# A change to a kernel

A Trainium2 kernel in raw Bass. Each change is traced through the code before it is run; then its result is given, and at the end why.

## The kernel

This version passes the check below. Parts that the changes do not touch are left out, as marked.

~~~python
import math
import concourse.bass as bass
from concourse import mybir
from contextlib import ExitStack
F32 = mybir.dt.float32
BF16 = mybir.dt.bfloat16
I32 = mybir.dt.int32
ALU = mybir.AluOpType
ACT = mybir.ActivationFunctionType
AX_X = mybir.AxisListType.X
def build(nc, ins, out):
    x_in = ins["L0_attn_x"]
    B, S, D = x_in.shape
    P = 128
    N = B * S
    NT = N // P
    TB = S // P
# ... lines 18 to 23 left out
    G = 4
# ... lines 25 to 28 left out
    E1 = ins["L1_ffn_expert_w"].shape[0]
# ... lines 30 to 32 left out
    NCTRL = ins["L1_attn_W_ctrl"].shape[1]
    sizes = [D, D // 2, D, D, D, D, H, H, D]
    OFF = [sum(sizes[:n]) for n in range(len(sizes) + 1)]
    C = N // P
    NC = S // C
    CG = 8
# ... lines 39 to 45 stand in the diff
    xs_dram = [nc.dram_tensor(f"sorted_x{l}", [NS * P, XW], F32, kind="Internal") for l in range(L)]
    y_dram = nc.dram_tensor("results", [N + NS * P, D], F32, kind="Internal")
    with ExitStack() as ctx:
        def sb(name, shape, dt=F32):
            return ctx.enter_context(nc.sbuf_tensor(name, shape, dt))
        def sem(name):
            return ctx.enter_context(nc.semaphore(name))
        PS = ctx.enter_context(nc.psum_tensor("PS", [P, 8, 512], F32))
        W1s = sb("W1s", [P, E * FF])
        W2s = sb("W2s", [P, E * FC * D])
        xres = sb("xres", [P, NT, D])
        xrow = sb("xrow", [P, NT, XW])
        xcur = xrow[:, :, 0:D]
        xT = sb("xT", [P, N])
# ... lines 60 to 67 left out
        ident = sb("ident", [P, P])
# ... lines 69 to 72 left out
        after = sb("after", [P, P])
# ... lines 74 to 92 left out
        mx = sb("mx", [P, NT])
        esum = sb("esum", [P, NT])
        wprob = sb("wprob", [P, NT])
        first = sb("first", [P, NT])
# ... lines 97 to 115 left out
        wc = sb("wc", [P, NCTRL])
        ew_raw = sb("ew_raw", [P, E1, D])
        ewT = sb("ewT", [P, E1 * D])
        ebias = ew_raw[:, 0:G, :]
        rw1 = sb("rw1", [P, E1])
        rb1 = sb("rb1", [P, E1])
# ... lines 122 to 126 left out
        ogbias = sb("ogbias", [P, D])
# ... lines 128 to 134 left out
        wo_m = sb("wo_m", [P, D])
        wo_v = sb("wo_v", [P, 2, D])
        headsel = sb("headsel", [P, H])
# ... lines 138 to 144 stand in the diff
        ab = sb("ab", [P, C, 2 * H])
        nvar = wraw[:, :, :].rearrange("p (n m) d -> p n (m d)", n=2)
        nstd = selbuf[:, :].rearrange("p (n m) -> p n m", n=2)
        pred = ex[:, :, :].rearrange("p t e -> p (t e)").rearrange("p (c h) -> p c h", h=H)
        scratch = wT[:, :, :].rearrange("p n d -> p (n d)")
        vprod = scratch[:, 0:8 * VC].rearrange("p (r i q c) -> p r i q c", r=2, i=2, q=2)
        yprod = scratch[:, 8 * VC:12 * VC].rearrange("p (r i c) -> p r i c", r=2, i=2)
        ysum = scratch[:, 12 * VC:14 * VC].rearrange("p (r c) -> p r c", r=2)
        y0 = sb("y0", [P, VC + 1, 2])
        lg1 = tcmpbuf[:, :].rearrange("p (n t e) -> p n t e", n=4, e=E1)
        sel = selbuf[:, :].rearrange("p (t e) -> p t e", t=NT)
        rev1 = rev[:, E - E1:E]
        U = 2 * S
        u = [W1s[:, n * U:(n + 1) * U] for n in range(4)] + [W2s[:, n * U:(n + 1) * U] for n in range(4)]
        pre = W1s[:, 0:3 * B * (K - 1 + S)].rearrange("p (n b t) -> p n b t", n=3, b=B)
# ... lines 160 to 166 left out
        Kc = qT[:, :].rearrange("p (t h i) -> p t h i", t=C, h=H)
        Qc = kT[:, :].rearrange("p (t h i) -> p t h i", t=C, h=H)
# ... lines 169 to 175 left out
        qeffT = u[4].rearrange("p (t c) -> p t c", t=C)
# ... lines 177 to 181 left out
        BD = W1s[:, 0:2 * U].rearrange("p (n b c m) -> p n b c m", n=2, b=B, c=CG)
        BDS = W1s[:, 2 * U:4 * U].rearrange("p (n b c m) -> p n b c m", n=2, b=B, c=CG)
        gate = u[5].rearrange("p (t d) -> p t d", d=D)
# ... lines 185 to 191 stand in the diff
        oinv = rt[:, :, :].rearrange("p t e -> p (t e)")
        oinvx = u[0]
        mT = u[1]
# ... lines 195 to 255 left out
        pd_ev = sem("pd_ev")
# ... lines 257 to 265 left out
        sel_ready = sem("sel_ready")
# ... lines 267 to 275 left out
        scan_mm = [sem(f"scan_mm{b}") for b in range(B)]
        s_ready = [sem(f"s_ready{b}") for b in range(B)]
        bds_ready = sem("bds_ready")
# ... lines 279 to 284 stand in the diff
        y0_ready = sem("y0_ready")
        v_ready = [sem(f"v_ready{r}") for r in range(2)]
        vsq_ready = sem("vsq_ready")
        vms_mm = sem("vms_mm")
        vstd_ready = sem("vstd_ready")
        vinv_ready = sem("vinv_ready")
# ... lines 291 to 293 left out
        gate_ev = sem("gate_ev")
# ... lines 295 to 322 left out
        def _(sp):
            for g in range(NG):
                sp.dma_start(xres[:, g * G:(g + 1) * G, :], x_tiles[:, g * G:(g + 1) * G, :]).then_inc(ld_x, 16)
# ... lines 326 to 364 left out
            for l in range(L):
# ... lines 366 to 382 left out
                for g in range(NG):
                    tt = slice(g * G, (g + 1) * G)
                    sp.dma_start(xcur[:, tt, :], y_tiles[:, tt, :]).then_inc(ld_tok[g], 16)
            sp.wait_ge(pads, 1)
            for t in range(G):
                sp.dma_start(ebias[32 * t:32 * t + E1, t, :], ins["L1_ffn_expert_b"][:, :]).then_inc(ld_ebias, 16)
            out_tiles = out.rearrange("b (t p) d -> p (b t) d", p=P)
            for n, g in enumerate(ORDER):
                sp.wait_ge(x3_ready, n + 1)
                sp.dma_start(out_tiles[:, g * G:(g + 1) * G, :], xres[:, g * G:(g + 1) * G, :]).then_inc(st_out, 16)
            sp.wait_ge(st_out, 16 * NG)
        @block.gpsimd
        def _(pool):
            seq = [0]
            def step(ins_):
                seq[0] += 1
                ins_.then_inc(pool_seq, 1)
                pool.wait_ge(pool_seq, seq[0])
# ... lines 401 to 431 left out
                                        base=-H * i, pattern=[[-1, H]], channel_multiplier=1))
            step(pool.tensor_scalar(headmean[:, :], headof[:, :], 1.0 / HD, None, ALU.mult))
            step(pool.memset(perm[:, :], 0.0))
# ... lines 435 to 441 stand in the diff
            for l in range(L):
                pool.wait_ge(xs_cleared[l], 16)
# ... lines 444 to 471 left out
            M4 = mpl.rearrange("p r i (c t) -> p r i c t", t=VL)
            Z3 = zneg.rearrange("p r (c t) -> p r c t", t=VL)
            def vec_step(t):
                for r in range(2):
                    seq[0] += 1
                    pool.tensor_tensor(vprod[:, r, :, :, :], M4[:, r, :, :, t].unsqueeze(2).to_broadcast([P, 2, 2, VC]),
                                       M4[:, :, :, :, t - 1], ALU.mult).then_inc(pool_seq, 1)
# ... lines 479 to 481 left out
                pool.tensor_tensor(M4[:, :, :, :, t], vprod[:, :, 0, :, :], vprod[:, :, 1, :, :],
                                   ALU.add).then_inc(pool_seq, 1)
                step(pool.tensor_tensor(ysum[:, :, :], yprod[:, :, 0, :], yprod[:, :, 1, :], ALU.add))
                o = pool.tensor_tensor(Z3[:, :, :, t], ysum[:, :, :], Z3[:, :, :, t], ALU.subtract)
                if t < VL - 1:
# ... lines 487 to 490 left out
            step(pool.tensor_scalar(Z3[:, :, :, 0], Z3[:, :, :, 0], -1.0, None, ALU.mult))
            for t in range(1, VEARLY):
                vec_step(t)
            pool.wait_ge(pd_ev, 6 + NG)
            pool.wait_ge(ab_ready, 1)
            pool.tensor_tensor(bKc, Kc, ab[:, :, H:2 * H].unsqueeze(3).to_broadcast([P, C, H, HD]),
                               ALU.mult).then_inc(bk_ready, 1)
            pool.wait_ge(pd_ev, 6 + 2 * NG)
            for t in range(C):
# ... lines 500 to 502 left out
                pool.tensor_tensor(qX[t % 2], X[(t + 1) % 2], Qc[:, t, :, :].unsqueeze(1).to_broadcast([P, 2 * HD, H, HD]),
                                   ALU.mult).then_inc(r_ready, 1)
                for v in range(VEARLY + 2 * t, min(VL, VEARLY + 2 * t + 2)):
                    vec_step(v)
            pool.wait_ge(r_ready, C)
# ... lines 508 to 521 stand in the diff
                for b in range(B):
                    pool.wait_ge(s_ready[b], CG * (g + 1) - 1)
                    c0 = b * NC + g * CG
                    pool.tensor_tensor(BDS[:, g % 2, b, :, :].rearrange("p c (j h) -> p (c j) h", h=H),
# ... lines 526 to 531 stand in the diff
            def step(ins_):
                seq[0] += 1
                ins_.then_inc(dve_seq, 1)
                dve.wait_ge(dve_seq, seq[0])
            def layernorm_stats():
                step(dve.tensor_reduce(stat[:, 0, :], xres[:, :, :], AX_X, ALU.add))
                step(dve.tensor_scalar(stat[:, 0, :], stat[:, 0, :], 1.0 / D, None, ALU.mult))
                step(dve.tensor_tensor(xcur[:, :, :], xres[:, :, :],
                                       stat[:, 0, :].unsqueeze(2).to_broadcast([P, NT, D]), ALU.subtract))
                sq = xT[:, :].rearrange("p (t d) -> p t d", t=NT)
                step(dve.tensor_tensor(sq, xcur[:, :, :], xcur[:, :, :], ALU.mult))
                step(dve.tensor_reduce(stat[:, 1, :], sq, AX_X, ALU.add))
            dve.wait_ge(ld_x, 16 * NG)
            layernorm_stats()
            dve.tensor_scalar(stat[:, 2, :], stat[:, 1, :], 1.0 / D, 1e-5, ALU.mult, ALU.add).then_inc(ln_var, 1)
            dve.wait_ge(ln_std, 1)
            step(dve.reciprocal(stat[:, 1, :], stat[:, 3, :]))
            for g in range(NG):
                tt = slice(g * G, (g + 1) * G)
                dve.tensor_tensor(xcur[:, tt, :], xcur[:, tt, :],
                                  stat[:, 1, tt].unsqueeze(2).to_broadcast([P, G, D]), ALU.mult).then_inc(layer_x, 1)
# ... lines 553 to 555 left out
            def route(l):
# ... lines 557 to 559 left out
                if l == 0:
                    dve.tensor_scalar(ldec[:, 0, :], lg[:, :, E], bd[:, 0:1], None, ALU.add).then_inc(dec_eps, 1)
# ... lines 562 to 593 left out
            def attention(b):
# ... lines 595 to 612 left out
                for g in range(TB // G):
                    dve.wait_ge(proj_mm, b * (TB // G) + g + 1)
                    tt = slice(b * TB + g * G, b * TB + (g + 1) * G)
                    dve.scalar_tensor_tensor(out=xres[:, tt, :], in0=PS[:, 6 + g, :].rearrange("p (t d) -> p t d", t=G),
                                             scalar=oscale[:, 0:1], in1=xres[:, tt, :],
                                             op0=ALU.mult, op1=ALU.add).then_inc(attn_added, 1)
            def prepare():
                dve.wait_ge(ld_l1, LD_L1)
                dve.wait_ge(consts1, 1)
                for n in range(2):
                    dve.wait_ge(pd_mm, n + 1)
                    dve.tensor_copy(ewT[:, n * 512:(n + 1) * 512], PS[:, 6 + n, :]).then_inc(pd_ev, 1)
                dve.tensor_copy(wmrow16[:, :, :], wmrow[:, :].unsqueeze(2).to_broadcast([1, HD, H])).then_inc(diag_ready, 1)
# ... lines 626 to 632 left out
                dve.tensor_copy(wmcol[:, :], PS[:, 6, 0:1]).then_inc(pd_ev, 1)
                dve.wait_ge(pd_ev, 3)
# ... lines 635 to 655 left out
            for l in range(L):
# ... lines 657 to 660 left out
                if l == 0:
                    dve.wait_ge(dec_sig, 1)
                    dve.tensor_scalar(ldec[:, 1, :], ldec[:, 1, :], 1e-8, None, ALU.add).then_inc(dec_eps, 1)
# ... lines 664 to 676 left out
            for g in range(NG):
                dve.wait_ge(ld_tok[g], 16 * L)
                tt = slice(g * G, (g + 1) * G)
                dve.wait_ge(attn_added, B * (TB // G))
                dve.tensor_tensor(xres[:, tt, :], xres[:, tt, :], xcur[:, tt, :], ALU.add).then_inc(x2_ready, 1)
            dve.wait_ge(x2_ready, NG)
            layernorm_stats()
            dve.tensor_scalar(stat[:, 2, :], stat[:, 1, :], 1.0 / D, 1e-5, ALU.mult, ALU.add).then_inc(ln_var, 1)
            dve.wait_ge(ln_std, 2)
            step(dve.reciprocal(stat[:, 1, :], stat[:, 3, :]))
            for g in range(NG):
                tt = slice(g * G, (g + 1) * G)
                dve.tensor_tensor(xcur[:, tt, :], xcur[:, tt, :],
                                  stat[:, 1, tt].unsqueeze(2).to_broadcast([P, G, D]), ALU.mult).then_inc(layer_x, 1)
# ... lines 691 to 696 left out
            dve.tensor_tensor(abraw[:, :, :], bank().rearrange("p (t h) -> p t h", t=C),
                              abbias[:, :].unsqueeze(1).to_broadcast([P, C, 2 * H]), ALU.add).then_inc(pd_ev, 1)
            dve.wait_ge(pd_ev, job[0])
# ... lines 700 to 710 left out
            def sumsq(n):
                dve.tensor_scalar(nvar[:, n, :], bank()[:, 0:C * H], 1e-12, None, ALU.add).then_inc(pd_ev, 1)
                dve.wait_ge(pd_ev, job[0])
# ... lines 714 to 733 left out
            dve.reciprocal(nvar, nstd).then_inc(nrm_rec, 1)
            dve.wait_ge(nrm_rec, 1)
            for n, dst in enumerate((Kc, Qc)):
                inv = nvar[:, n, :].rearrange("p (t h) -> p t h", t=C)
                for g in range(NG):
                    tt = slice(g * G, (g + 1) * G)
# ... lines 740 to 745 left out
                    o.then_inc(pd_ev, 1)
                    dve.wait_ge(pd_ev, job[0])
            dve.tensor_tensor(lg1[:, 0, :, :], bank()[:, 0:NT * E1].rearrange("p (t e) -> p t e", t=NT),
                              rb1[:, :].unsqueeze(1).to_broadcast([P, NT, E1]), ALU.add).then_inc(pd_ev, 1)
            dve.wait_ge(pd_ev, job[0])
            step(dve.tensor_reduce(mx[:, :], lg1[:, 0, :, :], AX_X, ALU.max))
            dve.tensor_tensor(lg1[:, 1, :, :], lg1[:, 0, :, :], mx[:, :].unsqueeze(2).to_broadcast([P, NT, E1]),
                              ALU.subtract).then_inc(sh1, 1)
            dve.wait_ge(sh1, 1)
            step(dve.scalar_tensor_tensor(out=lg1[:, 3, :, :], in0=lg1[:, 1, :, :], scalar=0.0,
                                          in1=rev1.unsqueeze(1).to_broadcast([P, NT, E1]),
                                          op0=ALU.is_ge, op1=ALU.mult))
            step(dve.tensor_reduce(first[:, :], lg1[:, 3, :, :], AX_X, ALU.max))
            step(dve.tensor_tensor(lg1[:, 0, :, :], lg1[:, 3, :, :], first[:, :].unsqueeze(2).to_broadcast([P, NT, E1]),
                                   ALU.is_equal))
            dve.wait_ge(ex1, 1)
            step(dve.tensor_reduce(esum[:, :], lg1[:, 2, :, :], AX_X, ALU.add))
            step(dve.reciprocal(wprob[:, :], esum[:, :]))
            step(dve.memset(sel[:, :, :], 0.0))
            dve.tensor_tensor(sel[:, :, 0:E1], lg1[:, 0, :, :], wprob[:, :].unsqueeze(2).to_broadcast([P, NT, E1]),
                              ALU.mult).then_inc(sel_ready, 1)
            dve.wait_ge(sel_ready, 1)
# ... lines 768 to 773 stand in the diff
                step(dve.tensor_reduce(pred[:, :, :], tmp, AX_X, ALU.add))
                step(dve.tensor_tensor(pred[:, HD:2 * HD, :], pred[:, HD:2 * HD, :],
# ... lines 776 to 786 stand in the diff
                dve.tensor_tensor(xres[:, tt, :], xres[:, tt, :], PS[:, 2 * (g % 2), :].rearrange("p (t d) -> p t d", t=G),
                                  ALU.add).then_inc(eb_ev, 1)
            dve.wait_ge(eb_ev, NG)
            dve.wait_ge(trans_ev, 2)
            for b in range(B):
                dve.tensor_tensor(BD[:, 0, b, :, :].rearrange("p c (i h) -> p c i h", h=H),
                                  PT[:, :, b * NC:b * NC + CG].rearrange("p i c -> p c i").unsqueeze(3).to_broadcast([P, CG, HD, H]),
                                  headof[:, :].unsqueeze(1).unsqueeze(1).to_broadcast([P, CG, HD, H]),
                                  ALU.mult).then_inc(bd_first, 1)
            M4 = mpl.rearrange("p r i (c t) -> p r i c t", t=VL)
# ... lines 797 to 811 stand in the diff
                    step(dve.tensor_tensor(t4, M4[:, 1, n // 2, :, :],
                                           y0[:, 0:VC, n // 2].unsqueeze(2).to_broadcast([P, VC, VL]), ALU.mult))
                elif n == 1:
# ... lines 815 to 832 stand in the diff
                dve.tensor_copy(Sall[:, b * NC + 1, :], QT[:, :, b * NC]).then_inc(s_ready[b], 1)
            for c in range(1, NC - 1):
                for b in range(B):
# ... lines 836 to 847 stand in the diff
                dve.wait_ge(s_ready[b], NC - 1)
                c0 = b * NC + g * CG
                dve.tensor_tensor(BDS[:, g % 2, b, :, :].rearrange("p c (j h) -> p (c j) h", h=H),
# ... lines 851 to 858 stand in the diff
                src = PS[:, half, :].rearrange("p (c t) -> p c t", t=C)
                cc = slice(half * (P // NG), (half + 1) * (P // NG))
                dve.tensor_tensor(oT[:, half * 512:(half + 1) * 512].rearrange("p (c t) -> p c t", t=C), src,
                                  olocT[:, :, cc].rearrange("p t c -> p c t"), ALU.add).then_inc(o_ready, 1)
            def lengths(n):
                half = ORDER[n]
                dve.wait_ge(ostd_ready, n + 1)
                dve.reciprocal(oinv[:, half * G * H:(half + 1) * G * H],
                               ostd[:, half * G * H:(half + 1) * G * H]).then_inc(oinv_ready, 1)
            def normed(n):
# ... lines 869 to 871 left out
                cols = slice(half * 512, (half + 1) * 512)
                dve.scalar_tensor_tensor(out=mT[:, cols], in0=oT[:, cols], scalar=wmcol[:, 0:1], in1=PS[:, 6 + n % 2, :],
                                         op0=ALU.mult, op1=ALU.mult).then_inc(m_ready, 1)
            def result(n):
                half = ORDER[n]
                tt = slice(half * G, (half + 1) * G)
                dve.wait_ge(out_mm, n + 1)
                dve.wait_ge(vp_ev, NG)
                dve.wait_ge(gate_ev, NG)
# ... lines 881 to 883 left out
                dve.tensor_tensor(xres[:, tt, :], xres[:, tt, :], xcur[:, tt, :], ALU.add).then_inc(x3_ready, 1)
# ... lines 885 to 901 left out
        def _(act):
            act.wait_ge(ln_var, 1)
            act.activation(stat[:, 3, :], stat[:, 2, :], ACT.Sqrt).then_inc(ln_std, 1)
            def tokens_T(l):
                for g in range(NG):
                    act.wait_ge(xt_tr, l * NG + g + 1)
                    act.activation(xT[:, g * 512:(g + 1) * 512], PS[:, g % 2, :], ACT.Copy).then_inc(xt_ready, 1)
            def qkv():
                for n in range(3 * NG):
# ... lines 911 to 917 left out
                    act.activation(dst, bank, ACT.Copy).then_inc(qkv_ready, 1)
            def attention(b):
                for j in reversed(range(TB)):
# ... lines 921 to 924 left out
                    act.activation(wdec[:, n % 2, 0:w], dist[:, S - w:S], ACT.Exp,
                                   scale=ldec[:, 2, b * TB + j:b * TB + j + 1]).then_inc(decay_w, 1)
                act.wait_ge(ret_mm, (b + 1) * TB)
                for h in range(S // 512):
                    if b:
                        act.wait_ge(proj_mm, b * (TB // G))
                    act.activation(retT[:, h * 512:(h + 1) * 512], PS[:, 4 + h, :], ACT.Copy).then_inc(ret_ev, 1)
            def tile_act(l, i, c):
# ... lines 933 to 939 left out
                if c >= 2:
# ... lines 941 to 945 left out
                    act.activation(yring[:, r, :], PS[:, 4 + c % 2, 0:D], ACT.Copy,
                                   scale=slot_w[:, r:r + 1]).then_inc(y_ev, 1)
# ... lines 948 to 968 left out
            act.activation(stat[:, 3, :], stat[:, 2, :], ACT.Sqrt).then_inc(ln_std, 1)
# ... lines 970 to 993 left out
            act.wait_ge(pd_ev, 4)
# ... lines 995 to 1002 left out
            act.activation(cosp, angp, ACT.Sin, scale=0.5).then_inc(sincos, 1)
# ... lines 1004 to 1009 left out
            act.wait_ge(pd_ev, 6)
            act.activation(nstd, nvar, ACT.Sqrt).then_inc(nrm_std, 1)
            for g in range(NG):
                evac(Vc[:, g * G:(g + 1) * G, :, :].rearrange("p t h i -> p (t h i)"), ACT.Copy)
# ... lines 1014 to 1016 left out
            evac(selT, ACT.Copy)
            def reads_evac(g):
                act.wait_ge(rT_mm, G * (g + 1))
                tt = slice(g * G, (g + 1) * G)
                act.activation(qeffT[:, tt, :].rearrange("p t c -> p (t c)"), PS[:, g % 2, :], ACT.Copy).then_inc(rT_ev, 1)
                act.activation(olocT[:, tt, :].rearrange("p t c -> p (t c)"), PS[:, 2 + g % 2, :], ACT.Copy).then_inc(rT_ev, 1)
            act.wait_ge(ab_ready, 1)
            act.wait_ge(xstate0, 1)
            for t in range(C):
                if t:
                    act.wait_ge(x_new, t)
                for h in range(H):
                    o = act.activation(aX[:, :, h, :], X[t % 2][:, :, h, :],
                                       ACT.Copy, scale=ab[:, t, h:h + 1])
                o.then_inc(ax_ready, 1)
                if t % G == 1 and t > G:
                    reads_evac(t // G - 1)
# ... lines 1034 to 1041 stand in the diff
            for n in range(2):
                trans_evac(n, PT[:, 4 * n:4 * n + 4, :].rearrange("p i c -> p (i c)"))
            for n in range(2):
# ... lines 1045 to 1049 left out
            PTb = PT.rearrange("p i (b c) -> p b c i", b=B)
            def vec_proj(half):
                act.wait_ge(vp_mm, half + 1)
                act.wait_ge(vinv_ready, 1)
                g = ORDER[half]
                for t in range(g * G, (g + 1) * G):
                    o = act.activation(vproj[:, t, :], PS[:, 1 + half % 2 * 2, t % G * D:(t % G + 1) * D],
                                       ACT.Copy, scale=vinv[:, t:t + 1])
                o.then_inc(vp_ev, 1)
            for g in range(1, NC // CG):
                if g >= 2:
                    for b in range(B):
                        act.wait_ge(scan_mm[b], CG * (g - 1) - 1)
                for h in range(H):
# ... lines 1064 to 1079 stand in the diff
            def squares(n):
                half = ORDER[n]
                act.wait_ge(o_ready, n + 1)
                act.activation(osq[:, half * 512:(half + 1) * 512], oT[:, half * 512:(half + 1) * 512],
                               ACT.Square).then_inc(osq_ready, 1)
            def roots(n):
                half = ORDER[n]
                act.wait_ge(oms_mm, n + 1)
                act.activation(ostd[:, half * G * H:(half + 1) * G * H], PS[:, 4 + n % 2, 0:G * H], ACT.Sqrt,
                               bias=eps_col[:, 0:1]).then_inc(ostd_ready, 1)
            def spread(n):
                half = ORDER[n]
                act.wait_ge(oinv_ready, n + 1)
                act.activation(oinvx[:, half * 512:(half + 1) * 512].rearrange("p (t j h) -> p t j h", j=HD, h=H),
                               oinv[:, half * G * H:(half + 1) * G * H].rearrange("p (t h) -> p t h", h=H)
                               .unsqueeze(2).to_broadcast([P, G, HD, H]), ACT.Copy).then_inc(oinvx_ready, 1)
# ... lines 1096 to 1108 left out
        def _(pe):
# ... lines 1110 to 1153 left out
            def attention(b):
# ... lines 1155 to 1181 left out
                if b:
                    pe.wait_ge(attn_added, b * (TB // G))
# ... lines 1184 to 1189 left out
            def prepare():
                pe.wait_ge(ld_l1, LD_L1)
                pe.wait_ge(pos_ready, B + 1)
# ... lines 1193 to 1197 left out
                pe.wait_ge(pd_ev, 1)
                pe.matmul(PS[:, 6, 0:1], wmrow16[0:1, :, :].rearrange("p i h -> p (i h)"), ident[0:1, 0:1],
                          start=True, stop=True).then_inc(pd_mm, 1)
                pe.wait_ge(pd_ev, 3)
            def tile_mm(l, i, c):
                k = i * R + c
                at = l * NS
                if c < NS:
                    pe.wait_ge(ld_tile[c % R], passed(l, i, c) * 16)
                    pe.transpose(PS[:, c % 2, 0:P], xring[:, c % R, 0:D], ident[:, :]).then_inc(x_tr, 1)
# ... lines 1208 to 1226 left out
            for l in range(L):
# ... lines 1228 to 1237 left out
                if l < B:
                    attention(l)
                    pe.wait_ge(attn_added, (l + 1) * (TB // G))
# ... lines 1241 to 1253 left out
            aj, dj = [0], [3]
# ... lines 1255 to 1260 left out
            def dbank():
                n = dj[0]
                dj[0] += 1
                pe.wait_ge(pd_ev, n - 1)
# ... lines 1265 to 1307 left out
            plane(OFF[2] + 1, 2)
            plane(OFF[1], 1)
# ... lines 1310 to 1322 left out
            for t in range(NT):
                m = pe.matmul(o[:, t * E1:(t + 1) * E1], xT[:, t * P:(t + 1) * P], rw1[:, :], start=True, stop=True)
            m.then_inc(pd_mm, 1)
            o = abank()
            pe.wait_ge(sel_ready, 1)
            for g in range(NG):
                m = pe.transpose(o[:, g * P:(g + 1) * P], sel[:, g * G:(g + 1) * G, :].rearrange("p t e -> p (t e)"),
# ... lines 1330 to 1345 stand in the diff
                for n in range(2):
                    for i in range(HD):
                        m = pe.matmul(PS[:, 2 * n + g % 2, (t % G) * P:(t % G + 1) * P],
                                      qX[t % 2].rearrange("p c h i -> p (c h) i")[:, n * P:(n + 1) * P, i], ident[:, :],
                                      start=(i == 0), stop=(i == HD - 1))
# ... lines 1351 to 1356 stand in the diff
                    if n < 2:
                        src = x.rearrange("p c h i -> p (c h) i")[:, 0:P, n * 4 + i]
                    else:
                        src = x[:, HD + (n - 2) * 4 + i, :, :].rearrange("p h i -> p (h i)")
                    m = pe.transpose(PS[:, 4 + n, i * P:(i + 1) * P], src, ident[:, :])
                m.then_inc(trans_mm, 1)
            def expert_bias(g):
                if g == 0:
                    pe.wait_ge(ld_ebias, 16 * G)
                    pe.wait_ge(rT_ev, 2 * (NG - 1))
                if g >= 2:
# ... lines 1368 to 1381 stand in the diff
                    pe.wait_ge(rT_ev, 2 * NG)
                    pe.wait_ge(eb_ev, NG)
                if c == NC // 2 and b == 0:
                    pe.wait_ge(vp_ev, NG)
                if c % CG == 0:
                    if g < NC // CG - 1:
                        pe.wait_ge(bds_ready, B * g + b + 1)
                    else:
                        pe.wait_ge(bds_last, b + 1)
                ch = b * NC + c
                pe.matmul(PS[:, ch // 32, (ch % 32) * C:(ch % 32 + 1) * C], BDS[:, g % 2, b, c % CG, :],
# ... lines 1393 to 1405 stand in the diff
                if n >= 2:
                    pe.wait_ge(vp_ev, n - 1)
                b = n % 2
                half = slice(b * 64, (b + 1) * 64)
                for t in range(G):
                    tb = ORDER[n] % 2 * G + t
                    for r in range(2):
                        m = pe.matmul(PS[:, 1 + 2 * b, t * D:(t + 1) * D], vT[half, r, tb * P:(tb + 1) * P], wo_v[half, r, :],
                                      start=(r == 0), stop=(r == 1))
                m.then_inc(vp_mm, 1)
# ... lines 1416 to 1418 left out
                pe.wait_ge(trans_ev, 3 + n)
                pe.matmul(PS[:, 6 + n, :], perm[:, :], QT0[:, n * 512:(n + 1) * 512],
                          start=True, stop=True).then_inc(trans_mm, 1)
# ... lines 1422 to 1429 stand in the diff
                elif c % CG == 0:
                    pe.wait_ge(bd_ready, c // CG)
                for b in range(B):
# ... lines 1433 to 1455 stand in the diff
                if n >= 2:
                    pe.wait_ge(ostd_ready, n - 1)
                for t in range(G):
                    tt = half * G + t
                    m = pe.matmul(PS[:, 4 + n % 2, t * H:(t + 1) * H], osq[:, tt * P:(tt + 1) * P], headmean[:, :],
                                  start=True, stop=True)
                m.then_inc(oms_mm, 1)
            def turn(n):
# ... lines 1464 to 1467 left out
                for t in range(G):
                    tt = half * G + t
                    m = pe.transpose(PS[:, 6 + n % 2, t * P:(t + 1) * P], oinvx[:, tt * P:(tt + 1) * P], ident[:, :])
                m.then_inc(oinv_tr, 1)
            def project(n):
                half = ORDER[n]
                pe.wait_ge(m_ready, n + 1)
                for t in range(G):
                    tt = half * G + t
# ... lines 1477 to 1517 left out
~~~

## The check

Each version is built for the chip and then run in the instruction-level simulator with its race detector on. The run must end, and the outputs must be finite and agree with the reference within bounds. A version can fail by a data race, a semaphore race, a deadlock, NaN or inf, wrong values, a read of memory that it has not written, or a refusal by the build. The simulator fills memory that was never written with NaN and refuses most reads of bytes that still belong to an earlier tile.

## Change 1, to the kernel above

~~~diff
--- before.py
+++ after.py
@@ -39,7 +39,7 @@
     VL = 32
     VC = S // VL
     ORDER = (0, 2, 1, 3)
-    VSUM, VINV = 26, 33
+    VSUM, VINV = 29, 35
     VEARLY = 8
     assert B * NC == P and B * (D // 2) == P and OFF[-1] == NCTRL
     assert D == P and (NS - PRE) % R == 0 and PRE > R
@@ -138,7 +138,7 @@
         headmean = sb("headmean", [P, H])
         headof = sb("headof", [P, H])
         perm = sb("perm", [P, P])
-        mean_col = sb("mean_col", [P, 1])
+        seqmean = sb("seqmean", [P, B])
         eps_col = sb("eps_col", [P, 1])
         ones_row = sb("ones_row", [1, P])
         abraw = sb("abraw", [P, C, 2 * H])
@@ -185,7 +185,8 @@
         vproj = u[6].rearrange("p (t d) -> p t d", d=D)
         vT = zneg
         vsq = slotbuf[:, 0:U].rearrange("p (r t) -> p r t", r=2)
-        vstd, vinv = mx, first
+        vstd, vinv = mx[:, :].rearrange("p (b t) -> p b t", b=B), first
+        scaled = u[6].rearrange("p (n e o) -> p n e o", n=2, e=E1)
         oT = u[7]
         osq = wdec[:, :, :].rearrange("p b t -> p (b t)")
         ostd = ex[:, :, :].rearrange("p t e -> p (t e)")
@@ -279,6 +280,8 @@
         corr_mm = sem("corr_mm")
         y1_mm = sem("y1_mm")
         y1_ev = sem("y1_ev")
+        ysum_mm = sem("ysum_mm")
+        ysum_ev = sem("ysum_ev")
         o_ready = sem("o_ready")
         planes_ready = sem("planes_ready")
         vec_done = sem("vec_done")
@@ -435,7 +438,9 @@
             perm3 = perm[:, :].rearrange("p (i h) -> p i h", h=H)
             step(pool.affine_select(out=perm3, in_=perm3, compare_op=ALU.not_equal, fill=1.0,
                                     base=0, pattern=[[-1, HD], [-HD, H]], channel_multiplier=1))
-            step(pool.memset(mean_col[:, :], 1.0 / D))
+            step(pool.memset(seqmean[:, :], 0.0))
+            for b in range(B):
+                step(pool.memset(seqmean[b * P // B:(b + 1) * P // B, b:b + 1], 1.0 / D))
             step(pool.memset(eps_col[:, :], 1e-6))
             pool.memset(ones_row[:, :], 1.0).then_inc(consts1, 1)
             pool.wait_ge(consts1, 1)
@@ -508,14 +513,7 @@
             step(pool.memset(Sall[:, 0:1, :], 0.0))
             pool.memset(Sall[:, NC:NC + 1, :], 0.0).then_inc(s0_ready, 1)
             pool.wait_ge(s0_ready, 1)
-            pool.wait_ge(y0_ready, 1)
             t4 = angp.rearrange("p (c t) -> p c t", t=VL)
-            for i in range(2):
-                step(pool.tensor_tensor(t4, M4[:, 0, i, :, :], y0[:, 0:VC, i].unsqueeze(2).to_broadcast([P, VC, VL]), ALU.mult))
-                o = pool.tensor_tensor(Z3[:, 0, :, :], Z3[:, 0, :, :], t4, ALU.add)
-                if i == 0:
-                    step(o)
-            o.then_inc(v_ready[0], 1)
             for g in range(NC // CG - 1):
                 if g >= 2:
                     pool.wait_ge(corr_mm, B * CG * (g - 1))
@@ -526,6 +524,16 @@
                                        Sall[:, c0:c0 + CG, :].rearrange("p c j -> p (c j)").unsqueeze(2).to_broadcast([P, CG * HD, H]),
                                        headof[:, :].unsqueeze(1).to_broadcast([P, CG * HD, H]),
                                        ALU.mult).then_inc(bds_ready, 1)
+                if g == 1 or g == 2:
+                    i = g - 1
+                    pool.wait_ge(y0_ready, 1)
+                    step(pool.tensor_tensor(t4, M4[:, 0, i, :, :],
+                                            y0[:, 0:VC, i].unsqueeze(2).to_broadcast([P, VC, VL]), ALU.mult))
+                    o = pool.tensor_tensor(Z3[:, 0, :, :], Z3[:, 0, :, :], t4, ALU.add)
+                    if i == 0:
+                        step(o)
+                    else:
+                        o.then_inc(v_ready[0], 1)
         @block.vector
         def _(dve):
             seq = [0]
@@ -768,6 +776,9 @@
             dve.wait_ge(xstate0, 1)
             dve.wait_ge(bk_ready, 1)
             dve.wait_ge(pa_ev, PA_ALL)
+            def expert_sum(t):
+                dve.wait_ge(ysum_mm, t + 1)
+                dve.tensor_tensor(xres[:, t, :], xres[:, t, :], PS[:, 6, 0:D], ALU.add).then_inc(ysum_ev, 1)
             for t in range(C):
                 x, xn = X[t % 2], X[(t + 1) % 2]
                 step(dve.tensor_tensor(tmp, x, Kc[:, t, :, :].unsqueeze(1).to_broadcast([P, 2 * HD, H, HD]), ALU.mult))
@@ -776,11 +787,16 @@
                                        Vc[:, t, :, :].rearrange("p h j -> p j h"), ALU.subtract))
                 step(dve.tensor_tensor(tmp, pred[:, :, :].unsqueeze(3).to_broadcast([P, 2 * HD, H, HD]),
                                        bKc[:, t, :, :].unsqueeze(1).to_broadcast([P, 2 * HD, H, HD]), ALU.mult))
+                if t >= 2:
+                    expert_sum(t - 2)
                 dve.wait_ge(ax_ready, t + 1)
                 if t >= 2:
                     dve.wait_ge(r_ready, t - 1)
                 dve.tensor_tensor(xn, aX, tmp, ALU.subtract).then_inc(x_new, 1)
                 dve.wait_ge(x_new, t + 1)
+            for t in range(C - 2, C):
+                expert_sum(t)
+            dve.wait_ge(ysum_ev, C)
             for g in range(NG):
                 tt = slice(g * G, (g + 1) * G)
                 dve.wait_ge(eb_mm, g + 1)
@@ -797,15 +813,16 @@
             Z3 = zneg.rearrange("p r (c t) -> p r c t", t=VL)
             dve.wait_ge(vec_done, 1)
             step(dve.memset(y0[:, 0, :], 0.0))
-            for c in range(VC):
+            def vec_start(c):
                 step(dve.scalar_tensor_tensor(out=y0[:, c + 1, :], in0=M4[:, :, 0, c, VL - 1], scalar=y0[:, c, 0:1],
                                               in1=Z3[:, :, c, VL - 1], op0=ALU.mult, op1=ALU.add))
                 o = dve.scalar_tensor_tensor(out=y0[:, c + 1, :], in0=M4[:, :, 1, c, VL - 1], scalar=y0[:, c, 1:2],
                                              in1=y0[:, c + 1, :], op0=ALU.mult, op1=ALU.add)
                 if c < VC - 1:
                     step(o)
-            o.then_inc(y0_ready, 1)
-            dve.wait_ge(y0_ready, 1)
+                else:
+                    o.then_inc(y0_ready, 1)
+                    dve.wait_ge(y0_ready, 1)
             def vec_final(n):
                 t4 = sinp.rearrange("p (c t) -> p c t", t=VL)
                 if n % 2 == 0:
@@ -815,18 +832,6 @@
                     step(dve.tensor_tensor(Z3[:, 1, :, :], Z3[:, 1, :, :], t4, ALU.add))
                 else:
                     dve.tensor_tensor(Z3[:, 1, :, :], Z3[:, 1, :, :], t4, ALU.add).then_inc(v_ready[1], 1)
-            def expert_piece(n):
-                t, e = n // E1, n % E1
-                if n % 4 == 0:
-                    dve.wait_ge(y1_mm, n // 4 + 1)
-                o = dve.scalar_tensor_tensor(out=xres[:, t, :], in0=PS[:, 6 + e // 4, e % 4 * D:(e % 4 + 1) * D],
-                                             scalar=sel[:, t, e:e + 1], in1=xres[:, t, :],
-                                             op0=ALU.mult, op1=ALU.add)
-                if n % 4 < 3:
-                    step(o)
-                else:
-                    o.then_inc(y1_ev, 1)
-                    dve.wait_ge(y1_ev, n // 4 + 1)
             dve.wait_ge(trans_ev, 6)
             dve.wait_ge(s0_ready, 1)
             for b in range(B):
@@ -836,12 +841,13 @@
                     dve.wait_ge(scan_mm[b], c)
                     dve.tensor_tensor(Sall[:, b * NC + c + 1, :], PS[:, 4 + b, 0:HD], QT[:, :, b * NC + c],
                                       ALU.add).then_inc(s_ready[b], 1)
-                    expert_piece(2 * (c - 1) + b)
-                if 2 <= c < 6:
-                    vec_final(c - 2)
+                    if 2 * (c - 1) + b < VC:
+                        vec_start(2 * (c - 1) + b)
+                if VC // 2 < c <= VC // 2 + 4:
+                    vec_final(c - VC // 2 - 1)
                 if c == VINV:
                     dve.wait_ge(vstd_ready, 1)
-                    dve.reciprocal(vinv[:, :], vstd[:, :]).then_inc(vinv_ready, 1)
+                    dve.reciprocal(vinv[:, :], mx[:, :]).then_inc(vinv_ready, 1)
             g = NC // CG - 1
             dve.wait_ge(corr_mm, B * CG * (g - 1))
             for b in range(B):
@@ -851,8 +857,6 @@
                                   Sall[:, c0:c0 + CG, :].rearrange("p c j -> p (c j)").unsqueeze(2).to_broadcast([P, CG * HD, H]),
                                   headof[:, :].unsqueeze(1).to_broadcast([P, CG * HD, H]),
                                   ALU.mult).then_inc(bds_last, 1)
-            for n in range(2 * (NC - 2), NT * E1):
-                expert_piece(n)
             def reads(n):
                 half = ORDER[n]
                 dve.wait_ge(corr_mm, B * (NC // 2 if half % 2 == 0 else NC))
@@ -1034,8 +1038,16 @@
                 if 2 <= t < 2 + NG:
                     g = t - 2
                     act.wait_ge(gate_mm, g + 1)
-                    act.activation(gate[:, g * G:(g + 1) * G, :].rearrange("p t d -> p (t d)"), PS[:, 4 + g, :],
+                    act.activation(gate[:, g * G:(g + 1) * G, :].rearrange("p t d -> p (t d)"), PS[:, 7, :],
                                    ACT.Sigmoid).then_inc(gate_ev, 1)
+                if t >= 2:
+                    act.wait_ge(ysum_mm, t - 1)
+                act.wait_ge(y1_mm, t + 1)
+                act.wait_ge(sel_ready, 1)
+                for e in range(E1):
+                    o = act.activation(scaled[:, t % 2, e, :], PS[:, 4 + e // 4, e % 4 * D:(e % 4 + 1) * D], ACT.Copy,
+                                       scale=sel[:, t, e:e + 1])
+                o.then_inc(y1_ev, 1)
             def trans_evac(n, dst):
                 act.wait_ge(trans_mm, n + 1)
                 act.activation(dst, PS[:, (4, 5, 6, 7, 6, 7)[n], :], ACT.Copy).then_inc(trans_ev, 1)
@@ -1064,16 +1076,15 @@
                     o = act.activation(BD[:, g % 2, :, :, h::H], PTb[:, :, g * CG:(g + 1) * CG, :],
                                        ACT.Copy, scale=headof[:, h:h + 1])
                 o.then_inc(bd_ready, 1)
-                if g == 3:
+                if g == 4:
                     for r in range(2):
                         act.wait_ge(v_ready[r], 1)
                         act.wait_ge(v_ready[1 - r], 1)
                         act.activation(vsq[:, r, :], vT[:, r, :], ACT.Square).then_inc(vsq_ready, 1)
-                if g == 4:
-                    for b in range(B):
-                        act.wait_ge(vms_mm, b + 1)
-                        o = act.activation(vstd[:, b * TB:(b + 1) * TB], PS[:, 1 + 2 * b, 0:TB], ACT.Sqrt, bias=eps_col[:, 0:1])
-                    o.then_inc(vstd_ready, 1)
+                if g == 5:
+                    act.wait_ge(vms_mm, 1)
+                    act.activation(vstd[:, :], PS[:, 1, 0:NT].rearrange("p (t b) -> p b t", b=B), ACT.Sqrt,
+                                   bias=eps_col[:, 0:1]).then_inc(vstd_ready, 1)
                 if g == 5 or g == 6:
                     vec_proj(2 * (g - 5))
                     vec_proj(2 * (g - 5) + 1)
@@ -1330,16 +1341,34 @@
                                  ident[:, :])
             m.then_inc(pa_mm, 1)
             pe.wait_ge(pa_ev, PA_ALL)
+            pe.wait_ge(pd_ev, dj[0])
+            def expert_sum(t):
+                pe.wait_ge(y1_ev, t + 1)
+                if t:
+                    pe.wait_ge(ysum_ev, t)
+                for e in range(E1):
+                    m = pe.matmul(PS[:, 6, 0:D], ident[:, :], scaled[:, t % 2, e, :], start=(e == 0), stop=(e == E1 - 1))
+                m.then_inc(ysum_mm, 1)
             for t in range(C):
                 g = t // G
                 if t % G == 0 and g >= 2:
                     pe.wait_ge(rT_ev, 2 * (g - 1))
+                if t:
+                    pe.wait_ge(y1_ev, t)
+                for n in range(E1 * D // 512):
+                    m = pe.matmul(PS[:, 4 + n, :], xT[:, t * P:(t + 1) * P], ewT[:, n * 512:(n + 1) * 512],
+                                  start=True, stop=True)
+                m.then_inc(y1_mm, 1)
+                if t:
+                    expert_sum(t - 1)
                 if t < NG:
+                    if t:
+                        pe.wait_ge(gate_ev, t)
                     for n in range(G):
                         tt = t * G + n
-                        pe.matmul(PS[:, 4 + t, n * D:(n + 1) * D], xT[:, tt * P:(tt + 1) * P], wc[:, OFF[8]:OFF[9]],
+                        pe.matmul(PS[:, 7, n * D:(n + 1) * D], xT[:, tt * P:(tt + 1) * P], wc[:, OFF[8]:OFF[9]],
                                   start=True, stop=False)
-                        m = pe.matmul(PS[:, 4 + t, n * D:(n + 1) * D], ones_row[0:1, :], ogbias[0:1, :],
+                        m = pe.matmul(PS[:, 7, n * D:(n + 1) * D], ones_row[0:1, :], ogbias[0:1, :],
                                       start=False, stop=True)
                     m.then_inc(gate_mm, 1)
                 pe.wait_ge(r_ready, t + 1)
@@ -1351,6 +1380,8 @@
                 m.then_inc(rT_mm, 1)
             pe.wait_ge(x_new, C)
             pe.wait_ge(gate_ev, NG)
+            expert_sum(C - 1)
+            pe.wait_ge(ysum_ev, C)
             for n in range(4):
                 for i in range(4):
                     x = X[C % 2]
@@ -1368,14 +1399,6 @@
                     pe.wait_ge(eb_ev, g - 1)
                 pe.matmul(PS[:, 2 * (g % 2), :], selT[:, g * P:(g + 1) * P], ebias.rearrange("p t o -> p (t o)"),
                           start=True, stop=True).then_inc(eb_mm, 1)
-            def expert_piece(n):
-                t, e = n // E1, n % E1
-                if n % 4 == 0 and n >= 8:
-                    pe.wait_ge(y1_ev, n // 4 - 1)
-                m = pe.matmul(PS[:, 6 + e // 4, e % 4 * D:(e % 4 + 1) * D], xT[:, t * P:(t + 1) * P],
-                              ewT[:, e * D:(e + 1) * D], start=True, stop=True)
-                if n % 4 == 3:
-                    m.then_inc(y1_mm, 1)
             def correct(b, c):
                 g = c // CG
                 if c == 0 and b == 0:
@@ -1393,13 +1416,11 @@
                           qeffT[:, :, ch], start=True, stop=True).then_inc(corr_mm, 1)
             def vec_squares():
                 pe.wait_ge(vsq_ready, 2)
-                for b in range(B):
-                    half = slice(b * 64, (b + 1) * 64)
-                    for t in range(TB):
-                        for r in range(2):
-                            m = pe.matmul(PS[:, 1 + 2 * b, t:t + 1], vsq[half, r, t * P:(t + 1) * P], mean_col[half, :],
-                                          start=(r == 0), stop=(r == 1))
-                    m.then_inc(vms_mm, 1)
+                for t in range(TB):
+                    for r in range(2):
+                        m = pe.matmul(PS[:, 1, t * B:(t + 1) * B], vsq[:, r, t * P:(t + 1) * P], seqmean[:, :],
+                                      start=(r == 0), stop=(r == 1))
+                m.then_inc(vms_mm, 1)
             def vec_proj(n):
                 if n == 0:
                     pe.wait_ge(vstd_ready, 1)
@@ -1422,8 +1443,6 @@
             expert_bias(2)
             expert_bias(3)
             pe.wait_ge(trans_ev, 6)
-            for n in range(4):
-                expert_piece(n)
             for c in range(1, NC - 1):
                 if c == 1:
                     pe.wait_ge(bd_first, B)
@@ -1433,23 +1452,19 @@
                     pe.wait_ge(s_ready[b], c)
                     pe.matmul(PS[:, 4 + b, 0:HD], BD[:, (c // CG) % 2, b, c % CG, :], Sall[:, b * NC + c, :],
                               start=True, stop=True).then_inc(scan_mm[b], 1)
-                    n = 2 * (c - 1) + b + 4
-                    if n < NT * E1:
-                        expert_piece(n)
                     if c >= 2 * CG:
                         correct(b, c - 2 * CG)
                 if c == VSUM:
                     vec_squares()
                 if VINV <= c < VINV + 2:
                     vec_proj(c - VINV)
-                if VINV + CG <= c < VINV + CG + 2:
-                    vec_proj(c - VINV - CG + 2)
+                if VINV + 5 <= c < VINV + 7:
+                    vec_proj(c - VINV - 3)
             for c in range(NC - 1 - 2 * CG, NC):
                 for b in range(B):
                     correct(b, c)
             for b in range(B):
                 pe.wait_ge(s_ready[b], NC - 1)
-            pe.wait_ge(y1_ev, NT * E1 // 4)
             def mean_squares(n):
                 half = ORDER[n]
                 pe.wait_ge(osq_ready, n + 1)
~~~

### Trace

1. Hunks in order.
- `VSUM, VINV` go from 26, 33 to 29, 35.
- `mean_col` becomes `seqmean` [P, B]; `vstd` becomes a (b t) view of `mx`; the new `scaled` aliases `u[6]`, as `vproj` does.
- New semaphores `ysum_mm`, `ysum_ev`.
- Pool: `seqmean` memsets per partition half; the `y0` correction of `Z3[:, 0]` moves into the `BDS` loop at g = 1, 2.
- DVE: `expert_sum` adds bank 6 into `xres` inside the C loop; the `y0` recurrence becomes `vec_start`, called in the scan; `vec_final` moves later; `expert_piece` is removed.
- ACT: the gate is read from bank 7; `scaled` is written from banks 4 and 5; squares move to g == 4, `vstd` to g == 5.
- PE: expert matmuls into banks 4 and 5, sum into bank 6, gate into bank 7; `vec_squares` writes bank 1 only; `vec_proj` runs at new c; the `y1_ev` wait at the end goes.

2. Sizes. `half = slice(b * 64, ...)` and `B * (D // 2) == P` give B = 2. `B * NC == P` gives NC = 64. With `C = N // P` and `NC = S // C`, and four `ORDER` groups of G = 4 tiles: NT = C = 16, S = 1024, TB = 8, VC = 32, NC // CG = 8. The old `PS[:, 6 + e // 4, ...]` and `ewT` copies of 2 × 512 give E1 = 8. U = 2048 = 2 × 8 × 128, so `scaled` fits `u[6]` exactly.

3. C loop, cycles? At trip t PE waits `y1_ev >= t`, writes banks 4 and 5, then `expert_sum(t - 1)` waits `ysum_ev >= t - 1`. DVE raises that value in `expert_sum(t - 2)` during its own trip t, after `ysum_mm >= t - 1` (PE trip t - 1) and before `ax_ready >= t + 1`. ACT trip t raises `ax_ready` after `x_new >= t`, then waits `gate_mm`, `ysum_mm >= t - 1`, `y1_mm >= t + 1`. For t = 2: DVE needs `ysum_mm >= 1` from PE trip 1, which needs `y1_ev >= 1` from ACT trip 0. For t = 15: ACT needs `y1_mm >= 16`, which needs `y1_ev >= 15` from ACT trip 14. `gate_ev >= t` for t = 1..3 is raised in ACT trip t + 1, which needs `x_new >= t + 1` from DVE trip t, which needs only `ysum_mm >= t - 1`; the gate read stands ahead of the `y1_mm` wait. Every wait points backwards.

4. Banks in that loop. `y1_ev >= t` puts the PE write of banks 4 and 5 after ACT's reads of trip t - 1. `ysum_ev >= t` puts the bank 6 rewrite after DVE's read. `scaled[:, t % 2]` is rewritten after `ysum_mm >= t - 1`, the sum of slot t - 2. `pe.wait_ge(pd_ev, dj[0])` covers the earlier `dbank` readers. After the loop the transposes into banks 4 to 7 follow `y1_ev >= 16`, `ysum_ev >= 16` and `gate_ev >= 4`. What else `u[6]` held earlier is in lines left out.

5. Bank 1 in the scan has three writers: `vec_squares`, `vec_proj` with b = 0, and `correct`, which writes `PS[:, ch // 32, ...]` with `ch = b * NC + c`. Chunks 32..63 of b = 0 land in bank 1 and those of b = 1 in bank 3. The only guard is `if c == NC // 2 and b == 0: pe.wait_ge(vp_ev, NG)`, so all four projections must be evacuated first.

6. PE schedule for `vec_proj`. `VINV <= c < VINV + 2` gives n = 0, 1 at c = 35, 36. `VINV + 5 <= c < VINV + 7` gives n = 40 - 35 - 3 = 2 at c = 40 and n = 3 at c = 41. `correct(0, 32)` is issued at scan c = 32 + 16 = 48 and needs `vp_ev >= 4`.

7. ACT schedule. g = 5: `bd_ready` = 5 after `scan_mm >= 31`, then `vms_mm >= 1`, Sqrt, `vec_proj(0)`, `vec_proj(1)`, which wait `vp_mm` 1, 2 and `vinv_ready`. PE at c = 35 needs `vstd_ready`, which needs PE c = 29 and 31, both earlier. DVE at c = 35 raises `vinv_ready` after `scan_mm >= 35`. PE n = 2 needs `vp_ev >= 1`, raised by then. g = 6: waits `scan_mm >= 39`, `bd_ready` = 6, then `vp_mm` 3, 4 from c = 40, 41. PE needs `bd_ready >= 5` at c = 40 and `>= 6` at c = 48. g = 7 waits `scan_mm >= 47`. All these are met before they are needed.

8. `vec_squares` at c = 29 waits `vsq_ready >= 2`, raised at ACT g = 4 after `scan_mm >= 23` and both `v_ready`. `v_ready[1]`: `vec_final(0..3)` at DVE c = 17..20, after `vec_start(31)` at c = 16, b = 1 (2 × 15 + 1 = 31) and its `y0_ready` wait. `v_ready[0]`: Pool g = 2, after `corr_mm >= 16` and `s_ready >= 23`. `correct` starts at c = 16 with two per c, so `corr_mm` reaches 16 at c = 23, needing `bds_ready` of g = 0 only. Pool g = 1 raises `bds_ready` 3, 4 before waiting on `y0_ready`; PE needs them at c = 24. g = 2's values are needed at c = 32. Does anything before c = 29 hang on later work? Nothing found. `bd_ready` = 4 is raised ahead of the squares.

9. Pool ordering. At g = 1 both new instructions are stepped. At g = 2 the `t4` write follows the stepped add of g = 1, and the final add carries `v_ready[0]`, which ACT waits on. `t4` is not rewritten later. Pool writes `Z3[:, 0]` while DVE `vec_start` reads `Z3[:, :, c, VL - 1]`; `pool.wait_ge(y0_ready, 1)` puts the writes after the last step of that chain. DVE's `vec_final` touches `Z3[:, 1]` and `sinp`, disjoint from Pool's.

10. `vec_squares` values. Each t opens a two-matmul group in columns 2t, 2t + 1 and closes it before the next `start`. The Trainium skill, "PSUM — Partial Sum Buffer", states that a first matmul clears bits and not data, so finished columns stay. `seqmean` is zero on the other half, giving column t × 2 + b as the old per-b mean. `"p (t b) -> p b t"` writes `mx[:, b * 8 + t]`, the order `vinv[:, t]` had. Memsets start at partitions 0 and 64. `vstd_ready` orders ACT's bank 1 read before `vec_proj(0)`. The earlier ACT read of bank 1 is covered by `rT_ev >= 8` at c = 16.

11. Expert values. Tile t = 0..15, e = 0..7: bank 4 + e // 4, column block e % 4 matches `ewT[:, n * 512:...]`; the identity matmuls sum the scaled experts. `xres` updates end with `dve.wait_ge(ysum_ev, C)` before the bias add. The removed final `y1_ev` wait guarded banks 6 and 7, whose last readers now precede `trans_ev >= 6`. `y1_ev` and `y1_mm` each keep one incrementing engine.

12. Weighing. No cycle, count mismatch or unordered access appears in the printed lines. The riskiest new accesses are the rewrite of `scaled[:, t % 2]`, closed by `act.wait_ge(ysum_mm, t - 1)`, and the bank 6 rewrite, closed by `pe.wait_ge(ysum_ev, t)`. The remaining risk is the unseen earlier use of `u[6]`. The forecast is a pass.

Verdict before the run: it passes the check (chance of passing: 66 in 100).

### Result

The version passed the check.

## Why change 1 passed

A near version deadlocked:

~~~text
DeadlockException: Deadlock detected!
simulate(): machine quiescent with 51 timeline(s) still parked — deadlock:
  core 0 I-1552: parked on SemWait { wait: SyncWait { sync_type: semaphore, id: 205, ant_name: Some("y0_ready"), wait_mode: sem_ge_imm, wait_value: Some(1), wait_reg: None }, receive_overhead_ns: 35 }
  core 0 I-3824: parked on SemWait { wait: SyncWait { sync_type: semaphore, id: 193, ant_name: Some("scan_mm1"), wait_mode: sem_ge_imm, wait_value: Some(16), wait_reg: None }, receive_overhead_ns: 7 }
[cut]
~~~

From that version to this one (the hunks that bear on the fault; 3 others are left out):

~~~diff
--- before.py
+++ after.py
@@ -514,12 +514,5 @@
             pool.memset(Sall[:, NC:NC + 1, :], 0.0).then_inc(s0_ready, 1)
             pool.wait_ge(s0_ready, 1)
-            pool.wait_ge(y0_ready, 1)
             t4 = angp.rearrange("p (c t) -> p c t", t=VL)
-            for i in range(2):
-                step(pool.tensor_tensor(t4, M4[:, 0, i, :, :], y0[:, 0:VC, i].unsqueeze(2).to_broadcast([P, VC, VL]), ALU.mult))
-                o = pool.tensor_tensor(Z3[:, 0, :, :], Z3[:, 0, :, :], t4, ALU.add)
-                if i == 0:
-                    step(o)
-            o.then_inc(v_ready[0], 1)
             for g in range(NC // CG - 1):
                 if g >= 2:
@@ -532,4 +525,14 @@
                                        headof[:, :].unsqueeze(1).to_broadcast([P, CG * HD, H]),
                                        ALU.mult).then_inc(bds_ready, 1)
+                if g == 1 or g == 2:
+                    i = g - 1
+                    pool.wait_ge(y0_ready, 1)
+                    step(pool.tensor_tensor(t4, M4[:, 0, i, :, :],
+                                            y0[:, 0:VC, i].unsqueeze(2).to_broadcast([P, VC, VL]), ALU.mult))
+                    o = pool.tensor_tensor(Z3[:, 0, :, :], Z3[:, 0, :, :], t4, ALU.add)
+                    if i == 0:
+                        step(o)
+                    else:
+                        o.then_inc(v_ready[0], 1)
         @block.vector
         def _(dve):
~~~

The weak place is Pool's `pool.wait_ge(y0_ready, 1)`. The change moves the `y0` chain into the scan, so `y0_ready` is raised only by `vec_start(31)` at c = 16, b = 1, after `dve.wait_ge(scan_mm[b], c)`. In the earlier kernel it was raised before the scan, so an early wait was harmless.

The near version kept that wait ahead of the `BDS` loop. At c = 16 PE issues the b = 0 scan matmul, then `correct(0, 0)` waits on `bds_ready >= 1`. Pool raises that only past its `y0_ready` wait. The b = 1 matmul is never issued, `scan_mm1` stays at 15, and DVE never reaches `vec_start(31)`. The message shows both waits. I-3824 on `scan_mm1` 16 is likely DVE, since ACT waits on 7, 15, 23 and so on. I-1552 on `y0_ready` 1 is likely Pool. PE's wait is not in the printed part.

The rule comes from the code: a wait blocks everything behind it in its engine's stream. `if g == 1 or g == 2:` places the wait after `bds_ready` has reached 4. PE's needs at c = 16 (values 1, 2) and c = 24 (values 3, 4) are met without `y0_ready`. Neither version was run on a chip.

The trace in hindsight. Step 8 decided it: `bds_ready` 1 to 4 are raised before Pool waits on `y0_ready`, and `y0_ready` comes at c = 16, b = 1. Step 12 ranked `scaled` and bank 6 as riskiest and did not name this wait.

Step 3 is false in "needs only `ysum_mm >= t - 1`": DVE trip t also waits on `ax_ready >= t + 1` and, from t = 2, on `r_ready >= t - 1`. Pool's wait ahead of `r_ready` is left out.

Step 2 inferred sizes whose values are not printed; step 4's `dbank` cover rested on left-out lines. The doubt over earlier use of `u[6]` is settled for the simulator only.

To carry over. When a change moves the increment of a semaphore into a pipelined loop, list what each waiting engine still has queued behind its wait. Then check whether the loop needs any of it before the trip that raises the semaphore.
